# Cold-expert pipeline: the row-moving steps are redistributed over the pairs, with matching changes on the tensor, scalar and vector engines

A Trainium2 kernel in raw Bass, reviewed for correctness before it was run.

## The reference

~~~python
import numpy as np
import jax
import jax.numpy as jnp
def _softmax(x, axis=-1):
    return jax.nn.softmax(x, axis=axis)
def _gelu(x):
    return jax.nn.gelu(x, approximate=True)
def _silu(x):
    return jax.nn.silu(x)
def _sigmoid(x):
    return jax.nn.sigmoid(x)
def _layernorm(x, axis=-1, eps=1e-05):
    m = jnp.mean(x, axis=axis, keepdims=True)
    v = jnp.var(x, axis=axis, keepdims=True)
    return (x - m) / jnp.sqrt(v + eps)
def _scatter_add(tgt, idx, src, axis=0):
    return tgt.at[idx].add(src)
def _segment_sum(src, seg, n):
    return jax.ops.segment_sum(src, seg, n)
kernel_name = 'mk_gnn_ffn_d1_gnn_r64_720781'
def setup_inputs(seed: int=0):
    np.random.seed(seed)
    _w = jnp.asarray
    def _rec_inputs():
        import jax
        import jax.numpy as jnp
        _gk = jax.random.key(seed)
        x = -0.0003929 + 0.9999 * jax.random.normal(jax.random.fold_in(_gk, 1), (256, 1024), jnp.float32)
        src = jax.random.randint(jax.random.fold_in(_gk, 2), (8192,), 0, 256, jnp.int32)
        dst = jnp.minimum((256 * jax.random.uniform(jax.random.fold_in(_gk, 3), (8192,)) ** 2.0).astype(jnp.int32), 16383)
        _o = jnp.argsort(dst, stable=True)
        src = src[_o]
        dst = dst[_o]
        return (x, src, dst)
    x, src, dst = _rec_inputs()
    def _L0_gnn_setup():
        import jax, jax.numpy as jnp
        import numpy as np
        NH, NO = (64, 192)
        N = NH + NO
        E_HH, E_OO, E_HO = (128, 640, 256)
        E = E_HH + E_OO + E_HO
        D = 1024
        key = jax.random.key(seed)
        ks = jax.random.split(key, 12)
        w = lambda k, s: jax.random.normal(k, s, jnp.float32) * 0.02
        return {'n_f': jax.random.normal(ks[0], (N, D), jnp.float32), 'W_hh': w(ks[1], (2 * D, D)), 'b_hh': jnp.zeros((D,), jnp.float32), 'W_oo': w(ks[2], (2 * D, D)), 'b_oo': jnp.zeros((D,), jnp.float32), 'W_ho': w(ks[3], (2 * D, D)), 'b_ho': jnp.zeros((D,), jnp.float32), 'W_a': w(ks[4], (D, 1)), 'b_a': jnp.zeros((1,), jnp.float32), 'W_hn': w(ks[5], (2 * D, D)), 'b_hn': jnp.zeros((D,), jnp.float32), 'W_on': w(ks[6], (2 * D, D)), 'b_on': jnp.zeros((D,), jnp.float32), 'edge_src': jax.random.randint(ks[7], (E,), 0, N, jnp.int32), 'edge_dst': jax.random.randint(ks[8], (E,), 0, N, jnp.int32)}
    _L0_gnn_all = _L0_gnn_setup()
    _L0_gnn_in = {k: v for k, v in _L0_gnn_all.items() if k in ('W_hh', 'b_hh', 'W_oo', 'b_oo', 'W_ho', 'b_ho', 'W_a', 'b_a', 'W_hn', 'b_hn', 'W_on', 'b_on')}
    del _L0_gnn_all
    def _L0_ffn_setup():
        import jax, jax.numpy as jnp
        import numpy as np
        TOP_K = 4
        key = jax.random.key(seed)
        ks = jax.random.split(key, 5)
        B, T, D = (2, 1024, 1024)
        P, PD = (256, 32)
        return {'x': jax.random.normal(ks[0], (B, T, D), dtype=jnp.float32), 'hasher_w': jax.random.normal(ks[1], (PD, D), dtype=jnp.float32) * 0.03, 'keys': jax.random.normal(ks[2], (P, PD), dtype=jnp.float32) * 0.1, 'values_down': jax.random.normal(ks[3], (P, D, PD), dtype=jnp.float32) * 0.01, 'values_up': jax.random.normal(ks[4], (P, PD, D), dtype=jnp.float32) * 0.01, 'scale': jnp.full((1,), 0.1, dtype=jnp.float32)}
    _L0_ffn_all = _L0_ffn_setup()
    _L0_ffn_in = {k: v for k, v in _L0_ffn_all.items() if k in ('hasher_w', 'keys', 'values_down', 'values_up', 'scale')}
    del _L0_ffn_all
    return {'x': x, 'src': src, 'dst': dst, 'L0_gnn_W_hh': _L0_gnn_in['W_hh'], 'L0_gnn_b_hh': _L0_gnn_in['b_hh'], 'L0_gnn_W_oo': _L0_gnn_in['W_oo'], 'L0_gnn_b_oo': _L0_gnn_in['b_oo'], 'L0_gnn_W_ho': _L0_gnn_in['W_ho'], 'L0_gnn_b_ho': _L0_gnn_in['b_ho'], 'L0_gnn_W_a': _L0_gnn_in['W_a'], 'L0_gnn_b_a': _L0_gnn_in['b_a'], 'L0_gnn_W_hn': _L0_gnn_in['W_hn'], 'L0_gnn_b_hn': _L0_gnn_in['b_hn'], 'L0_gnn_W_on': _L0_gnn_in['W_on'], 'L0_gnn_b_on': _L0_gnn_in['b_on'], 'L0_ffn_hasher_w': _L0_ffn_in['hasher_w'], 'L0_ffn_keys': _L0_ffn_in['keys'], 'L0_ffn_values_down': _L0_ffn_in['values_down'], 'L0_ffn_values_up': _L0_ffn_in['values_up'], 'L0_ffn_scale': _L0_ffn_in['scale']}
def reference(x, src, dst, L0_gnn_W_hh, L0_gnn_b_hh, L0_gnn_W_oo, L0_gnn_b_oo, L0_gnn_W_ho, L0_gnn_b_ho, L0_gnn_W_a, L0_gnn_b_a, L0_gnn_W_hn, L0_gnn_b_hn, L0_gnn_W_on, L0_gnn_b_on, L0_ffn_hasher_w, L0_ffn_keys, L0_ffn_values_down, L0_ffn_values_up, L0_ffn_scale):
    import jax
    import jax.numpy as jnp
    def _L0_gnn_ref(n_f, W_hh, b_hh, W_oo, b_oo, W_ho, b_ho, W_a, b_a, W_hn, b_hn, W_on, b_on, edge_src, edge_dst):
        import jax, jax.numpy as jnp
        import numpy as np
        NH, NO = (64, 192)
        N = NH + NO
        E_HH, E_OO, E_HO = (128, 640, 256)
        E = E_HH + E_OO + E_HO
        D = 1024
        feat = jnp.concatenate([n_f[edge_src], n_f[edge_dst]], axis=1)
        e_hh = jax.nn.relu(feat[:E_HH] @ W_hh + b_hh)
        e_oo = jax.nn.relu(feat[E_HH:E_HH + E_OO] @ W_oo + b_oo)
        e_ho = jax.nn.relu(feat[E_HH + E_OO:] @ W_ho + b_ho)
        e_f = jnp.concatenate([e_hh, e_oo, e_ho], axis=0)
        logit = (e_f @ W_a + b_a)[:, 0]
        m = jax.lax.stop_gradient(jax.ops.segment_max(logit, edge_dst, num_segments=N))
        ex = jnp.exp(logit - m[edge_dst])
        den = jax.ops.segment_sum(ex, edge_dst, num_segments=N)
        alpha = ex / den[edge_dst]
        z_f = jax.ops.segment_sum(alpha[:, None] * n_f[edge_src], edge_dst, num_segments=N)
        nf2 = jnp.concatenate([n_f, z_f], axis=1)
        h_new = jax.nn.relu(nf2[:NH] @ W_hn + b_hn)
        o_new = jax.nn.relu(nf2[NH:] @ W_on + b_on)
        return jnp.concatenate([h_new, o_new], axis=0)
    def _L0_ffn_ref(x, hasher_w, keys, values_down, values_up, scale):
        import jax, jax.numpy as jnp
        import numpy as np
        TOP_K = 4
        h = jnp.einsum('btd,pd->btp', x, hasher_w)
        sim = jnp.einsum('btp,np->btn', h, keys)
        vals, idx = jax.lax.top_k(sim, TOP_K)
        w = jax.nn.softmax(vals, axis=-1)
        out = jnp.zeros_like(x)
        for k in range(TOP_K):
            ik = idx[..., k]
            vd = values_down[ik]
            vu = values_up[ik]
            proj = jax.nn.silu(jnp.einsum('btd,btdp->btp', x, vd))
            o = jnp.einsum('btp,btpd->btd', proj, vu)
            out = out + o * w[..., k:k + 1]
        return x + out * scale
    x = x + _L0_gnn_ref(_layernorm(x, axis=-1), L0_gnn_W_hh, L0_gnn_b_hh, L0_gnn_W_oo, L0_gnn_b_oo, L0_gnn_W_ho, L0_gnn_b_ho, L0_gnn_W_a, L0_gnn_b_a, L0_gnn_W_hn, L0_gnn_b_hn, L0_gnn_W_on, L0_gnn_b_on, src, dst)
    x = x + _L0_ffn_ref(_layernorm(x, axis=-1)[None], L0_ffn_hasher_w, L0_ffn_keys, L0_ffn_values_down, L0_ffn_values_up, L0_ffn_scale)[0]
    return x
_drawn_inputs = setup_inputs
def setup_inputs(seed=0):
    import zlib
    import numpy as np
    out = dict(_drawn_inputs(seed))
    spreads = {'L0_gnn_b_hh': (0.0, 2.0),
     'L0_gnn_b_oo': (0.0, 2.0),
     'L0_gnn_b_ho': (0.0, 2.0),
     'L0_gnn_b_hn': (0.0, 0.1),
     'L0_gnn_b_on': (0.0, 0.1)}
    factors = {'L0_gnn_W_hh': 64.0,
     'L0_gnn_W_oo': 40.526,
     'L0_ffn_hasher_w': 8.0,
     'L0_ffn_keys': 8.0,
     'L0_ffn_values_down': 8.0,
     'L0_ffn_values_up': 8.0}
    for name, (base, spread) in spreads.items():
        noise = np.random.default_rng([zlib.crc32(name.encode()), seed]).standard_normal(out[name].shape)
        drawn = base * np.exp(spread * noise) if base else spread * noise
        out[name] = jnp.asarray(drawn.astype(out[name].dtype))
    for name, factor in factors.items():
        out[name] = (out[name] * factor).astype(out[name].dtype)
    return out
~~~

## The kernel before

This version passed the check below.

Parts that the change does not touch are left out, as marked.

~~~python
from contextlib import ExitStack
import concourse.bass as bass
from concourse import mybir
from concourse.alu_op_type import AluOpType as ALU
F32 = mybir.dt.float32
F32R = mybir.dt.float32r
BF16 = mybir.dt.bfloat16
F16 = mybir.dt.float16
I32 = mybir.dt.int32
U32 = mybir.dt.uint32
ACT = mybir.ActivationFunctionType
RMAX = bass.bass_isa.ReduceOp.max
P = 128
N = 256
NT = N // P
D = 1024
C = D // P
HALF = 512
NH = 64
TURNED = 2 * N
TURNED_OWN = TURNED + P
E = 8192
ET = E // P
HEAD = 6
FIRST_TILE = [0, 1, HEAD]
JT = ET - HEAD
NBK = 16
WN = JT + NBK
MOST = WN - 1
COLS = HEAD + WN
IN_NF = 32
IN_RAW = 16
CHUNK = 4
REGS = 8
EARLY = 3
ROW_SETS = 4
COL_SETS = 6
ROW = 80
CHUNKS = (JT + CHUNK - 1) // CHUNK
STACK_BASE = (0, 64, 128, 192)
STACK_HI = (0, 64, 0, 64)
STACK_BLOCK = (0, 1, 2, 3)
PART = 16
ACT_WINDOWS = 48
PEN = 4
PIECES = 4
POOL_TURN = {28 + n: 14 + 2 * n for n in range(2 * PIECES)}
XP = 256
PD = 32
TOPK = 4
GX = 16
UNIT = 4096
WUNITS = 20
SLOT_W = WUNITS // 2
XT = XP // 2
PER = 12
TWINS = PER // 2
FIXED = GX // 2
HOTS = 3
HOT = HOTS * PER
FIRST_COLD = GX + HOT
COLD = (XP - FIRST_COLD) // PER
PAIRS = (COLD + 1) // 2
SLOTS = 64
PERW = PER * PD
BLK = PERW // P
SMALL = PERW * C
RAWS = 4
BATCHES = (PAIRS + 1) // 2
EPS = 1e-5
NEVER = -3.0e38
BLOCKS = GX * PD // P
def gnn_ffn(nc, x, src, dst, W_hh, b_hh, W_oo, b_oo, W_ho, b_ho, W_a, b_a, W_hn, b_hn, W_on, b_on,
            hasher_w, keys, values_down, values_up, scale, out):
    ctx = ExitStack()
    with ctx:
        def sb(name, shape, dt=F32, where=ctx):
            return where.enter_context(nc.sbuf_tensor(name, shape, dt))
        def sem(name):
            return ctx.enter_context(nc.semaphore(name))
# ... lines 81 to 192 left out
        def node_hot(w, count=1):
            kept, at = ((node_first, w) if w < IN_NF else (node_tail, w - IN_NF) if w < WN - IN_RAW
                        else (node_last, w - (WN - IN_RAW)))
            some = kept[:, at:at + count, :]
            return some[:, 0, :] if count == 1 else some
        pen_head = segall
        gap = segall[:].bitcast(F16)
# ... lines 200 to 251 left out
        ps = ctx.enter_context(nc.psum_tensor("ps", [P, 8 * HALF], F32))
# ... lines 253 to 379 left out
        xhi_moved = sem("xhi_moved")
        xhi_ready = sem("xhi_ready")
        xlo_moved = sem("xlo_moved")
        xlo_ready = sem("xlo_ready")
        lo_across = sem("lo_across")
        down_added = sem("down_added")
# ... lines 386 to 418 left out
        def sides(i):
            return range(min(2, COLD - 2 * i))
        units = [("hot down", 0), ("hot down", 1), ("hot up", 0)]
        for u in range(2, HOTS):
# ... lines 423 to 429 left out
        down_units = {n for n, (kind, _) in enumerate(units) if kind in ("hot down", "down")}
        def hot_down_unit(u):
            return unit_no["hot down", u]
        def hot_up_unit(u):
            return unit_no["hot up", u]
        def down_unit(i, a):
            return unit_no["down", 2 * i + a]
        def up_unit(i, a):
            return unit_no["up", 2 * i + a]
        def turn_of(n):
            return SLOT_W + 1 + n // 2
        def ring_half(t, n, j):
            if t is raw:
                flat = raw_ring[n % RAWS]
                if n in down_units:
                    return flat.rearrange("p (n c w) -> p c n w", n=PER, c=C)[:, 4 * j:4 * j + 4, :, :]
                return flat.rearrange("p (b h n) -> p b h n", b=BLK, h=2)[:, :, j, :]
            flat = t[:, n % 2, j * SMALL // 2:(j + 1) * SMALL // 2]
            return flat.rearrange("p (c n w) -> p c n w", c=4, n=PER) if n in down_units else\
                flat.rearrange("p (b n) -> p b n", b=BLK)
        def up_bank(i, a):
            return 4 if i == PAIRS - 1 else 6
        def sums_of(i, a):
            return (last_hi, last_lo) if i == PAIRS - 1 else (sum_hi, sum_lo)
        def cold_tiles(b):
            return min(4, COLD - 4 * b)
        def rows_hi(aT, c, t):
            return aT[:, c, NH:NH + P] if t == 0 else aT[:, c, N:N + P]
        def rows_lo(aT, c, t):
            if t:
                return aT[:, c, N + P:N + 2 * P]
            return aT[:, c, 2 * N:2 * N + P]
        def all_lo_first(aT, cs=slice(0, C)):
            return aT[:, cs, 0:N].rearrange("p c (a n) -> p c a n", n=NH)[:, :, 0:4:3, :]
        def halves(cn):
            return cn.rearrange("p c (a n) -> p c a n", n=NH)
        def table_pieces(h, t):
            return (slice(0, HALF), slice(HALF, D)) if h and t else (slice(0, D),)
        def pieces_before(k, h, t, n):
            return 10 * (k - 1) + 4 * h + 2 * (t + n)
        block = ctx.enter_context(nc.Block())
        @block.sync
        def _(sp):
            x_v = x.rearrange("(t p) n -> p t n", p=P)
            for t in range(NT):
                sp.dma_start(xt[:, t, :], x_v[:, t, :]).then_inc(x_loaded[t], 16)
            for u in range(WUNITS):
                s, n = u % 2, u // 2
                if u == 15:
# ... lines 479 to 505 left out
            for n, (kind, k) in enumerate(units):
                first = TWINS * k + (HOTS * TWINS if kind in ("down", "up") else 0)
                twins = nc.values_load_multi_w_load_instructions(
                    by_rank[0:1, first:first + TWINS], engines=[sp.engine], min_val=0, max_val=XT - 1,
                    skip_runtime_bounds_check_because="a permutation of the pairs of experts, from counted comparisons")[1]
                if n in (2, 3):
                    sp.wait_ge(lo_ready[n - 2], 2 * (SLOT_W + 1))
# ... lines 513 to 516 left out
                for q, twin in enumerate(twins):
                    if n in down_units:
                        to, of = down[:, q:q + 1, :, :], down_twins[:, bass.ds(twin, 1), :, :]
                    else:
                        to, of = up[q % 2:P:2, q // 2:q // 2 + 1, :], up_twins[:, bass.ds(twin, 1), :]
                    sp.dma_start(to, of).then_inc(raw_loaded[n % RAWS], 16)
# ... lines 523 to 529 left out
        def _(pool):
# ... lines 531 to 584 left out
            for n in range(CHUNKS):
                if n >= COL_SETS:
                    pool.wait_ge(permuted, n - COL_SETS + 1)
                for j in range(CHUNK * n, min(CHUNK * n + CHUNK, JT)):
                    last = nc.gpsimd.tensor_scalar(chunk_col[:, n % COL_SETS, j % CHUNK, 0:WN], iota16[:, 0:WN], keep[:, 2, j:j + 1],
                                                   keep[:, 0, j:j + 1], ALU.is_equal, ALU.mult)
# ... lines 591 to 654 left out
            def write_twice(i):
# ... lines 656 to 659 left out
                if i >= 2:
                    pool.wait_ge(put_turned, i - 1)
                count = len(sides(i))
                for t in range(NT):
                    last = nc.gpsimd.tensor_copy(pick_twice[:, i % 2, t, 0:count, :].rearrange("p j (k s) -> p j k s", k=2),
# ... lines 665 to 675 left out
        def _(act):
# ... lines 677 to 687 left out
            def hi(s, n, first=False, down=False, parts=(0, 1)):
                for j in parts:
                    act.wait_ge(loaded_late[s] if j and n < SLOT_W else loaded[s], 16 * n + 16)
                    if not first:
                        act.wait_ge(used[s], 2 * n + (j - 1))
# ... lines 693 to 733 left out
            def destination_columns(n):
                act.wait_ge(sorted_ready, 1)
                if n >= COL_SETS:
                    act.wait_ge(permuted, n - COL_SETS + 1)
                first, count = CHUNK * n, min(CHUNK, JT - CHUNK * n)
                if n:
                    act.wait_ge(dstcol_ready, n)
# ... lines 741 to 795 left out
            def window_columns(i):
                act.wait_ge(bcast_done, i + 1)
                if i:
                    act.wait_ge(onehot_ready, i)
                    act.wait_ge(hot_kept, i)
                else:
                    act.wait_ge(seg_done, HEAD)
                nc.scalar.activation(gap, bank(i % 2), ACT.Abs, bias=rel_neg[:, 0:1]).then_inc(gap_ready, 1)
# ... lines 804 to 890 left out
            def cold_silu(i):
                rows = slice(0, len(sides(i)) * SLOTS)
                act.wait_ge(down_added, 2 * i + len(sides(i)))
                nc.scalar.activation(act_g[rows, 0, 0:PERW], before_silu[rows, :], ACT.Silu).then_inc(silu_ready, 1)
            def gT_hi_part(g, to, turned_cols):
                act.wait_ge(gT_done, g + 1)
                nc.scalar.activation(to, turned_cols, ACT.Copy).then_inc(gThi_ready, 1)
            def cold_gT_hi(i):
                act.wait_ge(gT_done, 1 + HOTS + i + 1)
                some = slice(0, len(sides(i)))
                nc.scalar.activation(packed[i % 2][:, :, some, 0, :],
                                     bank(4)[:, 0:PERW].rearrange("p (b t s) -> p b t s", b=BLK, t=2)[:, :, some, :],
                                     ACT.Copy).then_inc(gThi_ready, 1)
            def x_hi_part(b, step):
                act.wait_ge(xhi_moved, 4 * b + step + 1)
                js = slice(0, cold_tiles(b))
                nc.scalar.activation(cold_x[b % 2][:, 2 * step:2 * step + 2, js, 0, :],
                                     bank(4).rearrange("p (c j s) -> p c j s", c=2, j=4)[:, :, js, :], ACT.Copy)\
                    .then_inc(xhi_ready, 1)
            def put_part(i):
                act.wait_ge(put_turned, i + 1)
                cols = len(sides(i)) * N
                nc.scalar.activation(put[:, i % 2, :, :].rearrange("p a n -> p (a n)")[:, 0:cols], bank(5)[:, 0:cols],
                                     ACT.Copy).then_inc(put_ready, 1)
# ... lines 915 to 936 left out
            ring_hi(5, (1,))
            ring_hi(6, (0,))
            gT_hi_part(3, gT_hi[:], bank(6, 2)[:, 0:2 * PERW])
            ring_hi(6, (1,))
            x_hi_part(0, 0)
            x_hi_part(0, 1)
            ring_hi(7, (0,))
            x_hi_part(0, 2)
            x_hi_part(0, 3)
            ring_hi(7, (1,))
            for i in range(PAIRS):
                nxt = [up_unit(i, a) for a in sides(i)] if i == PAIRS - 1 else [down_unit(i + 1, a) for a in sides(i + 1)]
                if i == 0:
                    send_across(0, 0)
                    ring_hi(nxt[0], (0,))
                    send_across(0, 1)
                    cold_silu(0)
                    ring_hi(nxt[0], (1,))
                    put_part(0)
                    cold_gT_hi(0)
                    x_hi_part(1, 0)
                    ring_hi(nxt[1], (0,))
                    x_hi_part(1, 1)
                    ring_hi(nxt[1], (1,))
                    continue
                ring_hi(up_unit(i - 1, 0), (0,))
                send_across(i, 0)
                ring_hi(up_unit(i - 1, 0), (1,))
                ring_hi(up_unit(i - 1, 1), (0,))
                if len(sides(i)) == 2:
                    send_across(i, 1)
                cold_silu(i)
                sum_hi_part(i - 1, 0, 0)
                sum_hi_part(i - 1, 0, 1)
                put_part(i)
                cold_gT_hi(i)
                ring_hi(up_unit(i - 1, 1), (1,))
                ring_hi(nxt[0], (0,))
                if i < PAIRS - 1:
                    x_hi_part(i // 2 + 1, 2 * (i % 2))
                ring_hi(nxt[0], (1,))
                sum_hi_part(i - 1, 1, 0)
                sum_hi_part(i - 1, 1, 1)
                if i < PAIRS - 1:
                    x_hi_part(i // 2 + 1, 2 * (i % 2) + 1)
                for n in nxt[1:]:
                    ring_hi(n)
            for a in sides(PAIRS - 1):
                for h in range(2):
                    sum_hi_part(PAIRS - 1, a, h)
        @block.vector
        def _(dve):
            links = [0]
            def link(ins):
                links[0] += 1
                ins.then_inc(chain, 1)
                dve.wait_ge(chain, links[0])
            def lo(s, n, down=False, parts=(0, 1)):
                for j in parts:
                    dve.wait_ge(hi_ready[s], 2 * n + (j + 1))
                    nc.vector.tensor_tensor(half(wlo, s, j, down), half(raw, s, j, down),
                                            half(whi, s, j, down).bitcast(F32), ALU.subtract)\
                        .then_inc(lo_ready[s], 1)
            def layer_norm(k, tiles, meanwhile=None):
                for t in tiles:
                    if k == 1:
                        dve.wait_ge(x_loaded[t], 16)
                    for j in range(2):
                        last = nc.vector.bn_stats(stats[:, t, j, :], xt[:, t, j * HALF:(j + 1) * HALF])
# ... lines 1006 to 1024 left out
            def turn_lo(k, t):
                dve.wait_ge(turned_hi, NT * k + t + 1)
                whole = turned_cn[k][t]
                at, to = ((NH, 2 * N), (N, N + P))[t] if k == 0 else (t * P, N + t * P)
                nc.vector.tensor_tensor(nT[:, :, to:to + P], whole, nT[:, :, at:at + P].bitcast(F32),
                                        ALU.subtract).then_inc(turned_lo, 1)
# ... lines 1031 to 1075 left out
            def places():
# ... lines 1077 to 1080 left out
                before = total[:]
                for n, step in enumerate((1, 2, 4, 8)):
                    now = windows[:, n % 2, :]
                    nc.vector.tensor_copy(now[:, 0:step], before[:, 0:step])
                    link(nc.vector.tensor_tensor(now[:, step:NBK], before[:, step:NBK], before[:, 0:NBK - step], ALU.add))
                    before = now
                link(nc.vector.tensor_tensor(bucket_first[:], before, total[:], ALU.subtract))
# ... lines 1088 to 1096 left out
            def window_rows():
                numbers = iota[:, 0:WN]
                kind, block = (t[:, 0:WN] for t in win_block)
                for o, ks in ((block, (4, 8, 12)), (kind, range(1, NBK))):
                    for k in ks:
                        first = bucket_first[:, k:k + 1]
                        if k == ks[0]:
                            link(nc.vector.tensor_scalar(o, numbers, first, None, ALU.is_ge))
                        else:
                            link(nc.vector.scalar_tensor_tensor(out=o, in0=numbers, scalar=first, in1=o,
                                                                op0=ALU.is_ge, op1=ALU.add))
# ... lines 1108 to 1116 left out
            def chunk_rows(n):
                dve.wait_ge(sorted_ready, 1)
                if n >= ROW_SETS:
                    dve.wait_ge(permuted, n - ROW_SETS + 1)
                for j in range(CHUNK * n, min(CHUNK * n + CHUNK, JT)):
                    last = nc.vector.tensor_scalar(chunk_row[:, n % ROW_SETS, j % CHUNK, :], iota16[:, 0:P], keep[:, 3, j:j + 1],
                                                   None, ALU.is_equal)
# ... lines 1124 to 1338 left out
            for t in range(NT):
                if t == 0:
                    dve.wait_ge(folded, 2)
                else:
                    dve.wait_ge(used[1], 2 * SLOT_W)
                nc.vector.scalar_tensor_tensor(out=xt[:, t, :], in0=bank(2 * t, 2), scalar=0.0,
# ... lines 1345 to 1404 left out
            def ranked_routes():
# ... lines 1406 to 1414 left out
                for k in range(TOPK):
                    for t in range(NT):
                        o = route if k == 0 else rtmp
                        last = nc.vector.tensor_scalar(o[:, t, cols], iota[:, cols], rank_k[:, t, k:k + 1],
                                                       tope[:, t, k:k + 1], ALU.is_equal, ALU.mult)
# ... lines 1420 to 1434 left out
            def cold_weights(n):
                dve.wait_ge(weights_moved, n + 1)
                for a in range(2):
                    some = slice(4 * n, 4 if n == 0 else (COLD + 1 - a) // 2)
                    count = some.stop - some.start
                    rows = slice(a * SLOTS, (a + 1) * SLOTS)
# ... lines 1441 to 1470 left out
            def cold_weigh(i):
                dve.wait_ge(silu_ready, 1 + HOTS + i + 1)
                count = len(sides(i)) * SLOTS
                to, of = interleaved(slice(0, count), 0)
                w = cold_route[0:count, i, :].rearrange("p (b m k) -> p m b k", b=BLK, m=2)
# ... lines 1476 to 1487 left out
            def cold_gT_lo(i):
                dve.wait_ge(gThi_ready, 1 + HOTS + i + 1)
                some = slice(0, len(sides(i)))
                both = packed[i % 2][:, :, some, :, :]
                nc.vector.tensor_tensor(both[:, :, :, 1, :],
                                        bank(4)[:, 0:PERW].rearrange("p (b t s) -> p b t s", b=BLK, t=2)[:, :, some, :],
                                        both[:, :, :, 0, :].bitcast(F32), ALU.subtract).then_inc(gTlo_ready, 1)
            def x_lo_part(b, step):
                dve.wait_ge(xlo_moved, 4 * b + step + 1)
                js = slice(0, cold_tiles(b))
                nc.vector.tensor_copy(cold_x[b % 2][:, 2 * step:2 * step + 2, js, 1, :],
                                      bank(5).rearrange("p (c j s) -> p c j s", c=2, j=4)[:, :, js, :]).then_inc(xlo_ready, 1)
            def sum_lo_part(i, a, h):
                dve.wait_ge(sumhi_ready, 4 * i + 2 * a + h + 1)
# ... lines 1502 to 1528 left out
            ring_lo(5, (1,))
            ring_lo(6, (0,))
            gT_lo_part(3, gT_lo[:], gT_hi[:], bank(6, 2)[:, 0:2 * PERW])
            ring_lo(6, (1,))
            x_lo_part(0, 0)
            x_lo_part(0, 1)
            ring_lo(7, (0,))
            x_lo_part(0, 2)
            x_lo_part(0, 3)
            ring_lo(7, (1,))
            for i in range(PAIRS):
                nxt = [up_unit(i, a) for a in sides(i)] if i == PAIRS - 1 else [down_unit(i + 1, a) for a in sides(i + 1)]
                if i == 0:
                    add_down(0, 0)
                    ring_lo(nxt[0], (0,))
                    add_down(0, 1)
                    cold_weigh(0)
                    ring_lo(nxt[0], (1,))
                    cold_gT_lo(0)
                    cold_weights(1)
                    x_lo_part(1, 0)
                    ring_lo(nxt[1], (0,))
                    x_lo_part(1, 1)
                    ring_lo(nxt[1], (1,))
                    continue
                ring_lo(up_unit(i - 1, 0), (0,))
                add_down(i, 0)
                ring_lo(up_unit(i - 1, 0), (1,))
                if len(sides(i)) == 2:
                    add_down(i, 1)
                ring_lo(up_unit(i - 1, 1), (0,))
                cold_weigh(i)
                sum_lo_part(i - 1, 0, 0)
                sum_lo_part(i - 1, 0, 1)
                cold_gT_lo(i)
                ring_lo(up_unit(i - 1, 1), (1,))
                ring_lo(nxt[0], (0,))
                if i < PAIRS - 1:
                    x_lo_part(i // 2 + 1, 2 * (i % 2))
                ring_lo(nxt[0], (1,))
                sum_lo_part(i - 1, 1, 0)
                sum_lo_part(i - 1, 1, 1)
                if i < PAIRS - 1:
                    x_lo_part(i // 2 + 1, 2 * (i % 2) + 1)
                for n in nxt[1:]:
                    ring_lo(n)
            for a in sides(PAIRS - 1):
                for h in range(2):
                    sum_lo_part(PAIRS - 1, a, h)
            dve.wait_ge(x3_ready, NT)
            for n in range(2 * NT):
                t, cols = n % 2, slice((n // 2) * HALF, (n // 2 + 1) * HALF)
                dve.wait_ge(summed, n + 1)
                nc.vector.scalar_tensor_tensor(out=xt[:, t, cols], in0=bank(2 * t + n // 2), scalar=scale_b[:, 0:1],
                                               in1=xt[:, t, cols], op0=ALU.mult, op1=ALU.add).then_inc(out_ready, 1)
        @block.tensor
        def _(pe):
            def transpose(o, i):
                k = i.shape[0]
                return nc.tensor.transpose(o, i, ident[0:k, 0:k])
            def turn(k, t):
                pe.wait_ge(norm_ready, k * NT + t + 1)
                for c in range(C):
                    last = transpose(turned_cn[k][t][:, c, :],
                                     nf[:, t, c * P:(c + 1) * P] if k == 0 else
                                     nf[:, t, :].rearrange("p (q c) -> p c q", c=C)[:, c, :])
                last.then_inc(turned, 1)
            pe.wait_ge(consts, 6)
# ... lines 1597 to 1622 left out
            def window_values(k, g, most):
                some = slice(g * REGS, min((g + 1) * REGS, WN))
                return nc.values_load_multi_w_load_instructions(
                    win_row[0:1, k, some], engines=[pe.engine], min_val=0, max_val=most,
# ... lines 1627 to 1636 left out
            def gather_head(i):
                q, oh = 2 * pair_of(i), ohx[:, i % 2, :, :]
                for side, tab in enumerate((tab_src, tab_dst)):
                    for n, b in enumerate(STACK_BLOCK):
                        for h in range(2):
                            if i == 1:
                                pe.wait_ge(tablo_ready, 4 * side + n + 1 + (2 * h if side and n > 1 else 0))
                            last = nc.tensor.matmul(bank(q + h), oh[:, 4 * side + b, :],
                                                    tab[:, b, h * HALF:(h + 1) * HALF],
# ... lines 1646 to 1664 left out
            def permute(n):
                pe.wait_ge(row_ready, n + 1)
                pe.wait_ge(srccol_ready, n + 1)
                pe.wait_ge(dstcol_ready, n + 1)
                for j in range(CHUNK * n, min(CHUNK * n + CHUNK, JT)):
                    last = nc.tensor.matmul(bank(3 if n < EARLY else 6)[:, 0:2 * WN], chunk_row[:, n % ROW_SETS, j % CHUNK, :],
                                            chunk_col[:, n % COL_SETS, j % CHUNK, :], start=j in (0, EARLY * CHUNK),
                                            stop=j in (EARLY * CHUNK - 1, JT - 1))
                last.then_inc(permuted, 1)
            def spread(i):
# ... lines 1675 to 1681 left out
                last.then_inc(bcast_done, 1)
            def between(k, h, c):
                if k == 1 and h == 0 and c == 1:
                    count_buckets()
# ... lines 1686 to 1697 left out
            def project(k, h):
# ... lines 1699 to 1710 left out
                def ready(c):
                    if c % 2 == 0:
                        pe.wait_ge(lo_ready[c // 4], 2 * (2 * k + h) + (c % 4) // 2 + 1)
                together = C if h == 0 else C // 2
                for c in range(together):
                    ready(c)
# ... lines 1717 to 1720 left out
                    if c % 2 == 1:
                        last.then_inc(used[c // 4], 1)
                    between(k, h, c)
                if h == 0:
                    return
# ... lines 1726 to 1771 left out
            for i in range(1, HEAD):
                pe.wait_ge(head_ready, i)
                if i < 3:
                    pe.wait_ge(headdst_pool, i)
                else:
                    pe.wait_ge(headdst_act, i - 2)
                if i == 2:
                    pe.wait_ge(part_out, 1)
                if i >= 4:
                    pe.wait_ge(dot_done, 2 if i == 4 else 4)
                gather_head(i)
                permute(EARLY - 1 + i)
# ... lines 1784 to 1878 left out
            def pair_windows(n):
                pe.wait_ge(oh_ready, n * REGS // PART + 1)
                pe.wait_ge(oh_act, min((n + 1) * REGS, ACT_WINDOWS))
                columns = window_values(3, n, 6 * N + 6 * NH)
                for w in range(n * REGS, min((n + 1) * REGS, MOST)):
                    nc.tensor.matmul(bank(4, 4)[0:NH, bass.ds(columns[w % REGS], 2 * NH)], oh_src[:, w, :],
                                     oh_dst[:, w, :, :], start=False, stop=False)
# ... lines 1886 to 1964 left out
            def hot_turn(u):
# ... lines 1966 to 1970 left out
                last.then_inc(gT_done, 1)
            def hot_up(u, between=None):
                n = hot_up_unit(u)
                pe.wait_ge(gTlo_ready, 2 + u)
                for k in range(2 * BLK):
# ... lines 1976 to 1981 left out
                    if k % BLK == BLK - 1:
                        last.then_inc(used[n % 2], 1)
                    if between and k % 2 == 1:
                        between(k // 2)
            def move_rows(b, step, i=None):
                count, tiles = 4 * b + step, cold_tiles(b)
                if step == 0:
                    pe.wait_ge(pick_ready, min(2 * b + 2, PAIRS))
                for parts, to, moved, evacuated in ((rows_hi2, 4, xhi_moved, xhi_ready), (rows_lo2, 5, xlo_moved, xlo_ready)):
                    if count:
                        pe.wait_ge(evacuated, count)
                    for k in range(2):
                        for t in range(NT):
                            last = nc.tensor.matmul(bank(to)[:, k * N:k * N + tiles * SLOTS], parts[t][:, 2 * step + k, :],
                                                    pick[:, t, 4 * b:4 * b + tiles, :].rearrange("p j s -> p (j s)"),
                                                    start=t == 0, stop=t == NT - 1)
                    last.then_inc(moved, 1)
            def move_weights(n):
                some = range(4 * n, 4 if n == 0 else PAIRS)
                pe.wait_ge(pick_ready, some.stop)
                for i in some:
                    count = len(sides(i))
                    o = bank(7)[0:count * SLOTS, XP + (i - 4 * n) * 2 * PER:XP + ((i - 4 * n) * 2 + count) * PER]
                    for t in range(NT):
                        theirs = route[:, t, FIRST_COLD:XP].rearrange("p (e j k) -> p j e k", j=COLD, k=2)
                        last = nc.tensor.matmul(o, pick[:, t, 2 * i:2 * i + count, :].rearrange("p j s -> p (j s)").bitcast(F32),
                                                theirs[:, 2 * i:2 * i + count, :, :], start=t == 0, stop=t == NT - 1)
                last.then_inc(weights_moved, 1)
            def turn_picks(i):
                pe.wait_ge(down_added, 2 * i + len(sides(i)))
                pe.wait_ge(twice_ready, i + 1)
                for a in sides(i):
                    for t in range(NT):
                        last = transpose(bank(5)[:, a * N + t * P:a * N + (t + 1) * P], pick_twice[:, i % 2, t, a, :])
                last.then_inc(put_turned, 1)
            def cold_down(i, a):
                n = down_unit(i, a)
                pe.wait_ge((xhi_ready, xlo_ready)[a], min(4 + 2 * i, 4 * BATCHES))
                pe.wait_ge(xlo_ready, 4 * (i // 2 + 1))
                for c in range(C):
                    if c % 4 == 0:
                        part_ready(n, c // 4)
                    rows = cold_x[i // 2 % 2][:, c, 2 * (i % 2) + a, :, :].rearrange("p a s -> p (a s)")
                    nc.tensor.matmul(bank(4 + a)[:, 0:PERW], rows, part_hi[n % 2][:, c, :], start=c == 0, stop=False)
                    last = nc.tensor.matmul(bank(4 + a)[:, 0:PERW], rows, part_lo[n % 2][:, c, :], start=False, stop=c == C - 1)
                    if c % 4 == 3:
                        last.then_inc(used[n % 2], 1)
            def cold_turn(i):
                pe.wait_ge(gw_ready, 1 + HOTS + i + 1)
                count = len(sides(i)) * SLOTS
                for b in range(BLK):
                    last = transpose(bank(4)[:, b * P:b * P + count], gw[0:count, 0, b * P:(b + 1) * P])
                last.then_inc(gT_done, 1)
            def cold_up(i, a):
                n = up_unit(i, a)
                pe.wait_ge(gTlo_ready, 1 + HOTS + i + 1)
                for h in range(2):
                    part_ready(n, h)
                    o = bank(up_bank(i, a) + h)
                    for b in range(BLK):
                        rows = packed[i % 2][:, b, a, :, :].rearrange("p a s -> p (a s)")
                        nc.tensor.matmul(o, rows, chunk_hi[n % 2][:, h * BLK + b, :], start=b == 0, stop=False)
                        last = nc.tensor.matmul(o, rows, chunk_lo[n % 2][:, h * BLK + b, :], start=False, stop=b == BLK - 1)
                    last.then_inc(used[n % 2], 1)
            def scatter(i, a):
                pe.wait_ge(put_ready, i + 1)
                for rows, ready in zip(sums_of(i, a), (sumhi_ready, sumlo_ready)):
                    for h in range(2):
                        pe.wait_ge(ready, 4 * i + 2 * a + h + 1)
                        for t in range(NT):
                            nc.tensor.matmul(bank(2 * t + h), put[:, i % 2, a, t_hi[t]], rows[:, h * HALF:(h + 1) * HALF],
                                             start=False, stop=False)
            turn(1, 0)
            pe.wait_ge(hash_loaded, 48)
            pe.wait_ge(x2_ready, 1)
            for c in range(C):
                transpose(bank(0)[:, c * PD:(c + 1) * PD], hash_w[:].rearrange("w (q c) -> w c q", c=C)[:, c, :])
            for t in range(NT):
                last = transpose(bank(0)[0:2 * PD, XP + t * P:XP + (t + 1) * P], keys_n[:, t, :])
            last.then_inc(hash_turned, 1)
            pe.wait_ge(turned_hi, NT + 1)
            for c in range(C):
                if c % 4 == 0:
                    pe.wait_ge(hi_ready[0], 2 * SLOT_W + c // 4 + 1)
                nc.tensor.matmul(bank(4), nT[:, c, t_hi[0]], down_hi[0][:, c, :], start=c == 0, stop=False)
            for c in range(C):
                if c % 4 == 0:
                    pe.wait_ge(lo_ready[0], 2 * SLOT_W + c // 4 + 1)
                if c == C // 2:
# ... lines 2071 to 2127 left out
            hot_up(1)
            pe.wait_ge(silu_ready, 4)
            hot_turn(2)
            pe.wait_ge(rowshi_ready, NT)
            pe.wait_ge(rowslo_ready, NT)
            move_rows(0, 0)
            hot_up(2, lambda b: move_rows(0, b + 1))
            for i in range(PAIRS):
                cold_down(i, 0)
                if i >= 2:
                    scatter(i - 2, 1)
                if len(sides(i)) == 2:
                    cold_down(i, 1)
                if i:
                    cold_up(i - 1, 0)
                else:
                    move_weights(1)
                turn_picks(i)
                cold_turn(i)
                if i:
                    scatter(i - 1, 0)
                if i < PAIRS - 1:
                    pe.wait_ge(gTlo_ready, 1 + HOTS + i + 1)
                    pe.wait_ge(put_ready, i + 1)
                    move_rows(i // 2 + 1, 2 * (i % 2))
                if i:
                    cold_up(i - 1, 1)
                if i < PAIRS - 1:
                    move_rows(i // 2 + 1, 2 * (i % 2) + 1)
            pe.wait_ge(put_ready, PAIRS)
            cold_up(PAIRS - 1, 0)
            scatter(PAIRS - 2, 1)
            for h in range(2):
                for rows, ready in ((last_hi, sumhi_ready), (last_lo, sumlo_ready)):
                    pe.wait_ge(ready, 4 * (PAIRS - 1) + h + 1)
                    for t in range(NT):
                        last = nc.tensor.matmul(bank(2 * t + h), put[:, (PAIRS - 1) % 2, 0, t_hi[t]],
                                                rows[:, h * HALF:(h + 1) * HALF], start=False, stop=rows is last_lo)
                        if rows is last_lo:
                            last.then_inc(summed, 1)
_INS = ['x', 'src', 'dst', 'L0_gnn_W_hh', 'L0_gnn_b_hh', 'L0_gnn_W_oo', 'L0_gnn_b_oo', 'L0_gnn_W_ho', 'L0_gnn_b_ho',
        'L0_gnn_W_a', 'L0_gnn_b_a', 'L0_gnn_W_hn', 'L0_gnn_b_hn', 'L0_gnn_W_on', 'L0_gnn_b_on', 'L0_ffn_hasher_w',
        'L0_ffn_keys', 'L0_ffn_values_down', 'L0_ffn_values_up', 'L0_ffn_scale']
def kernel(**inputs):
    import numpy as _np
    import concourse.bacc as _bacc
    from concourse import mybir as _mybir
    from concourse.bass_utils import run_bass_kernel_spmd as _run
    nc = _bacc.Bacc("TRN2", target_bir_lowering=False, num_devices=1)
    arrays, args = {}, []
    for name in _INS:
        a = _np.ascontiguousarray(inputs[name])
        arrays[f"in_{name}_dram"] = a
        args.append(nc.dram_tensor(f"in_{name}_dram", a.shape, _mybir.dt.from_np(a.dtype), kind="ExternalInput").ap())
    out = nc.dram_tensor("out_0_dram", (N, D), _mybir.dt.float32, kind="ExternalOutput").ap()
# ... lines 2183 to 2186 left out
~~~

## The change

The cold phase gathers token rows for the next batch of experts in four steps, which used to be split two and two over the even and odd pair of a batch. The new version does three steps in the even pair and one in the odd pair. It places the second step between the two halves of `cold_up`, so that the tensor engine has matmuls to run while the scalar and vector engines empty banks 4 and 5. `moves_of` and `moved_by` hold the schedule and its counts so that the three engines agree.

~~~diff
--- before.py
+++ after.py
@@ -1,5 +1,6 @@
 from contextlib import ExitStack
+from functools import partial
 import concourse.bass as bass
 from concourse import mybir
 from concourse.alu_op_type import AluOpType as ALU
 F32 = mybir.dt.float32
@@ -450,8 +451,12 @@
         def up_bank(i, a):
             return 4 if i == PAIRS - 1 else 6
         def sums_of(i, a):
             return (last_hi, last_lo) if i == PAIRS - 1 else (sum_hi, sum_lo)
+        def moves_of(i):
+            return ((0, 1, 2) if i % 2 == 0 else (3,)) if i < PAIRS - 1 else ()
+        def moved_by(i):
+            return min(4 + 2 * i + i % 2, 4 * BATCHES)
         def cold_tiles(b):
             return min(4, COLD - 4 * b)
         def rows_hi(aT, c, t):
             return aT[:, c, NH:NH + P] if t == 0 else aT[:, c, N:N + P]
@@ -957,8 +962,9 @@
                     x_hi_part(1, 0)
                     ring_hi(nxt[1], (0,))
                     x_hi_part(1, 1)
                     ring_hi(nxt[1], (1,))
+                    x_hi_part(1, 2)
                     continue
                 ring_hi(up_unit(i - 1, 0), (0,))
                 send_across(i, 0)
                 ring_hi(up_unit(i - 1, 0), (1,))
@@ -970,16 +976,18 @@
                 sum_hi_part(i - 1, 0, 1)
                 put_part(i)
                 cold_gT_hi(i)
                 ring_hi(up_unit(i - 1, 1), (1,))
+                if moves_of(i):
+                    x_hi_part(i // 2 + 1, moves_of(i)[0])
                 ring_hi(nxt[0], (0,))
-                if i < PAIRS - 1:
-                    x_hi_part(i // 2 + 1, 2 * (i % 2))
+                if len(moves_of(i)) > 1:
+                    x_hi_part(i // 2 + 1, 1)
                 ring_hi(nxt[0], (1,))
                 sum_hi_part(i - 1, 1, 0)
                 sum_hi_part(i - 1, 1, 1)
-                if i < PAIRS - 1:
-                    x_hi_part(i // 2 + 1, 2 * (i % 2) + 1)
+                if len(moves_of(i)) > 1:
+                    x_hi_part(i // 2 + 1, 2)
                 for n in nxt[1:]:
                     ring_hi(n)
             for a in sides(PAIRS - 1):
                 for h in range(2):
@@ -1549,8 +1557,9 @@
                     x_lo_part(1, 0)
                     ring_lo(nxt[1], (0,))
                     x_lo_part(1, 1)
                     ring_lo(nxt[1], (1,))
+                    x_lo_part(1, 2)
                     continue
                 ring_lo(up_unit(i - 1, 0), (0,))
                 add_down(i, 0)
                 ring_lo(up_unit(i - 1, 0), (1,))
@@ -1561,16 +1570,18 @@
                 sum_lo_part(i - 1, 0, 0)
                 sum_lo_part(i - 1, 0, 1)
                 cold_gT_lo(i)
                 ring_lo(up_unit(i - 1, 1), (1,))
+                if moves_of(i):
+                    x_lo_part(i // 2 + 1, moves_of(i)[0])
                 ring_lo(nxt[0], (0,))
-                if i < PAIRS - 1:
-                    x_lo_part(i // 2 + 1, 2 * (i % 2))
+                if len(moves_of(i)) > 1:
+                    x_lo_part(i // 2 + 1, 1)
                 ring_lo(nxt[0], (1,))
                 sum_lo_part(i - 1, 1, 0)
                 sum_lo_part(i - 1, 1, 1)
-                if i < PAIRS - 1:
-                    x_lo_part(i // 2 + 1, 2 * (i % 2) + 1)
+                if len(moves_of(i)) > 1:
+                    x_lo_part(i // 2 + 1, 2)
                 for n in nxt[1:]:
                     ring_lo(n)
             for a in sides(PAIRS - 1):
                 for h in range(2):
@@ -2015,9 +2026,9 @@
                         last = transpose(bank(5)[:, a * N + t * P:a * N + (t + 1) * P], pick_twice[:, i % 2, t, a, :])
                 last.then_inc(put_turned, 1)
             def cold_down(i, a):
                 n = down_unit(i, a)
-                pe.wait_ge((xhi_ready, xlo_ready)[a], min(4 + 2 * i, 4 * BATCHES))
+                pe.wait_ge((xhi_ready, xlo_ready)[a], moved_by(i))
                 pe.wait_ge(xlo_ready, 4 * (i // 2 + 1))
                 for c in range(C):
                     if c % 4 == 0:
                         part_ready(n, c // 4)
@@ -2031,9 +2042,9 @@
                 count = len(sides(i)) * SLOTS
                 for b in range(BLK):
                     last = transpose(bank(4)[:, b * P:b * P + count], gw[0:count, 0, b * P:(b + 1) * P])
                 last.then_inc(gT_done, 1)
-            def cold_up(i, a):
+            def cold_up(i, a, between=()):
                 n = up_unit(i, a)
                 pe.wait_ge(gTlo_ready, 1 + HOTS + i + 1)
                 for h in range(2):
                     part_ready(n, h)
@@ -2042,8 +2053,11 @@
                         rows = packed[i % 2][:, b, a, :, :].rearrange("p a s -> p (a s)")
                         nc.tensor.matmul(o, rows, chunk_hi[n % 2][:, h * BLK + b, :], start=b == 0, stop=False)
                         last = nc.tensor.matmul(o, rows, chunk_lo[n % 2][:, h * BLK + b, :], start=False, stop=b == BLK - 1)
                     last.then_inc(used[n % 2], 1)
+                    if h == 0:
+                        for work in between:
+                            work()
             def scatter(i, a):
                 pe.wait_ge(put_ready, i + 1)
                 for rows, ready in zip(sums_of(i, a), (sumhi_ready, sumlo_ready)):
                     for h in range(2):
@@ -2148,13 +2162,14 @@
                     scatter(i - 1, 0)
                 if i < PAIRS - 1:
                     pe.wait_ge(gTlo_ready, 1 + HOTS + i + 1)
                     pe.wait_ge(put_ready, i + 1)
-                    move_rows(i // 2 + 1, 2 * (i % 2))
+                    move_rows(i // 2 + 1, moves_of(i)[0])
+                more = [partial(move_rows, i // 2 + 1, step) for step in moves_of(i)[1:2]]
                 if i:
-                    cold_up(i - 1, 1)
-                if i < PAIRS - 1:
-                    move_rows(i // 2 + 1, 2 * (i % 2) + 1)
+                    cold_up(i - 1, 1, more)
+                for step in moves_of(i)[1 if i == 0 else 2:]:
+                    move_rows(i // 2 + 1, step)
             pe.wait_ge(put_ready, PAIRS)
             cold_up(PAIRS - 1, 0)
             scatter(PAIRS - 2, 1)
             for h in range(2):
~~~

## The check

The check is the build for the chip, then a run in the instruction-level simulator with its race detector on. The run must end, and the outputs must be finite and agree with the reference within bounds. The ways it can end:

A. it passes
B. a data race: two accesses to the same memory (SBUF, PSUM or DRAM) that nothing orders, a PSUM bank conflict among them
C. a semaphore race: a wait that different increments can meet, or an increment or clear that is not ordered with a wait and can change what the wait sees
D. deadlock or hang: instructions wait on each other for ever, whether the build finds the cycle, the simulator stops, or the run times out
E. NaN or inf turns up in an output or on the way
F. wrong values: finite, but they differ from the reference by more than the check allows
G. a read of memory that was never written or still holds another tile's data, or an access out of bounds
H. the build refuses the kernel: no space, an operand or instruction that the hardware rules do not allow, or a check of the builder such as low-precision accumulation
I. the chip stops the program with an error

## The review, before the run

The constants give COLD = 17, PAIRS = 9, BATCHES = 5. `sides(i)` has two entries up to pair 7 and one for pair 8.

**Steps issued.** Pair 0 calls step 0, skips `cold_up`, then runs `moves_of(0)[1:]`, which is steps 1 and 2. Pairs 2, 4 and 6 run step 0, step 1 through `more`, and step 2 from the `[2:]` slice. Odd pairs run step 3 only, and pair 8 runs none. Batches 1 to 4 each get steps 0 to 3 in order, 20 moves with batch 0, so `count = 4 * b + step` equals the number of earlier moves. The scalar and vector streams list the same steps: (0,1,2) in the special case for pair 0, one under `if moves_of(i)`, two under `len(moves_of(i)) > 1`.

**Counts in `cold_down`.** `moved_by` gives 4, 7, 8, 11, 12, 15, 16, 19, 20 for pairs 0 to 8. The moves issued before each pair are exactly those numbers. So bank 4 (side 0, `xhi_ready`) and bank 5 (side 1, `xlo_ready`) are emptied before `cold_down` overwrites them. All of batch `i // 2` is present as well, since `moved_by(i)` is at least `4 * (i // 2 + 1)` and the second wait covers the low parts. Without the `i % 2` term, the third move would still be in its bank at an odd pair; the term is there.

**Banks 4 and 5 within a pair.** `cold_turn` and `turn_picks` fill them. The first move comes after waits on `gTlo_ready` and `put_ready`, so DVE has finished bank 4 and ACT bank 5. Each later move waits for `evacuated` at `count`. For pair 8, `cold_up(8, 0)` uses banks 4 and 5 after `gTlo_ready` 13 and `put_ready` 9.

**The move inside `cold_up`.** It runs only in pairs 2, 4 and 6, where `up_bank` is 6, so its banks are disjoint from 4 and 5. The bank 6 group has already had its `stop`, and bank 7 opens afterwards.

**Deadlock.** This deserves the most work. With the visible unit order, pair i, from 1 to 7, uses units 4i+4 to 4i+7, and `nxt` starts at 4i+8. The inner move waits for `x_hi_part(b, 0)` and `x_lo_part(b, 0)`. Ahead of these is the second half of unit 4i+7, which needs only `cold_down(i, 1)` consumed. That is earlier on PE. Next, `ring_hi(nxt[0], (0,))` needs `cold_up(i-1, 0)`, also earlier, and `x_hi_part(b, 1)` needs the inner move itself.

The second half of `cold_up(i-1, 1)` needs the second half of unit 4i+7, already converted before `x_hi_part(b, 0)`. Step 2 waits for evacuation 4b+2, which ACT and DVE reach before their sum parts. Those sum parts need `cold_up`, which PE issues before step 2. `ring_hi(nxt[1])` comes last and needs `cold_up(i-1, 1)`. No cycle appears.

**`cold_x` reuse.** Batch b overwrites batch b-2, last read in `cold_down(2b-3, 1)`. Its first move is issued in pair 2b-2, later on PE, and evacuation waits on `xhi_moved` or `xlo_moved`. Odd-pair step 3 writes the buffer not being read.

**Other buffers.** `sum_hi`, `sum_lo`, `put` and `packed` keep their order against `scatter` and `cold_up`. Bank 7 after `move_weights(1)` is protected: `cold_down(1, 1)` waits for `xlo_ready` 7, which follows `cold_weights(1)` on DVE.

**Python, layout and numerics.** `[1 if i == 0 else 2:]` parses as intended, and `partial` binds `step` by value. Shapes and arithmetic are unchanged. `pick_ready` is still waited for at step 0, in the same place.

**Least trust.** Hidden code is the remaining risk. Storage aliased with chunks 4 and 5 of `cold_x[1]` would now be written in pair 0 instead of pair 1, and a hidden local named `partial` would break the build. Nothing shown suggests either.

Chances: A 92%, B 2.5%, C 0.5%, D 2.5%, E 0.3%, F 1%, G 0.4%, H 0.7%, I 0.1%.

Forecast: A

## The result

The version passed the check. It also gave the right result on a Trainium2 chip.

## Which parts matter

Each of these was run through the same check:

- the change without its part at lines 961 to 976 (from `continue`) of the kernel before: deadlocked ("DeadlockException: Deadlock detected! / simulate(): machine quiescent with 21 timeline(s) still parked — deadlock: /   core 0 I-10417: parked on SemWait { wait: SyncWait { sync_type: semaphore, id: 228, ant_name: Some("xhi_ready"), wait_mode: sem_ge_imm, wait_value: Some(7), wait_reg: None }, receive_overhead_ns: 12 }")

## Why

Banks 4 and 5 are shared by the row moves, `cold_down`, `cold_turn` and `turn_picks`. A reuse that follows a row move depends on PE, ACT and DVE agreeing on how many moves have been issued and emptied.

**The new wait in `cold_down`.** `moved_by(i)` gives 4, 7, 8, 11, 12, 15, 16, 19, 20 for pairs 0 to 8. On PE, `move_rows` has been called exactly that often before each pair: four times for batch 0, then three times in each even pair and once in each odd pair up to pair 7. `pe.wait_ge((xhi_ready, xlo_ready)[a], moved_by(i))` therefore holds `cold_down` off bank 4 + a until the last move there has been copied out. Without the `i % 2` term, pair 1 would wait for 6 while the seventh move could still be unread in the bank. That slip was not run.

**The matching copies on ACT, which the run decides.** With the part at lines 961 to 976 left out, ACT ends pair 0 with `x_hi_part(1, 0)` and `x_hi_part(1, 1)`, so `xhi_ready` stands at 4 + 2 = 6.

- PE has by then issued steps 0, 1 and 2 of batch 1 in pair 0, since step 2 needs only a count of 6. It then reaches `cold_down(1, 0)`, which waits for 7.
- The only call that could give 7 is the old `x_hi_part(i // 2 + 1, 2 * (i % 2))`, which is `x_hi_part(1, 2)` in pair 1. On ACT it stands after `put_part(1)`.
- `put_part(1)` waits for `put_turned` to reach 2. That comes from `turn_picks(1)`, which on PE follows `cold_down(1, 0)`.

So PE waits for a copy that ACT has placed behind PE's own later work. The message shows this wait, `xhi_ready` with value 7. `move_rows(1, 3)` would also wait for 7, but it stands later on PE and is not reached. In the full change, `x_hi_part(1, 2)` stands at the end of ACT's pair 0, ahead of everything in pair 1 that needs `cold_down(1, 0)`.

**The same boundary at later pairs.** In pairs 2, 4 and 6, `x_hi_part(i // 2 + 1, 2)` comes after the sum parts, still inside the even pair. What precedes it on ACT depends on `cold_up(i - 1, 1)` and on moves that PE issues in the same pair. The next pair's `cold_down` then finds 4b + 3. DVE carries the same list with `x_lo_part`.

**The move inside `cold_up`.** In pairs 2, 4 and 6 step 1 runs after half `h == 0`, whose last matmul has `stop=b == BLK - 1`. The unit being read belongs to pair i - 1, so `up_bank` is 6 and the halves use banks 6 and 7, while the move writes 4 and 5. The move waits for 4b + 1, which is `x_hi_part(b, 0)`. ACT issues that after the second half of `up_unit(i - 1, 1)`, whose ring buffer was last read by `cold_down(i, 1)`, earlier on PE.

**First move of a pair.** The waits on `gTlo_ready` and `put_ready` were kept, so banks 4 and 5 have been read before `move_rows` overwrites them.

**`cold_x`.** Batch b overwrites batch b - 2, last read by `cold_down` in pair 2b - 3. The first move of batch b is in pair 2b - 2, and each copy waits for its move. An odd pair's step 3 writes the buffer that the pair is not reading.

**Not settled.** No run without the DVE part, without `moved_by`, or with the inner move placed elsewhere is shown. The ACT wait that held the failing run is not named: `send_across` is called earlier in pair 1 and may have stopped ACT before `put_part(1)`. Whether the new order is faster is not shown either.

## On a chip

A simulator pass alone leaves open how accesses to banks 4 to 7 meet under real timing; the Trainium skill's PSUM page states that colliding reads can return wrong data, near the edge of the overlap even without an error. Here the reported right result on a Trainium2 chip supports the ordering, though it says nothing about speed.

## The review in hindsight

The forecast was right. The step that decided it was matching the moves issued on PE with `moved_by`, 4, 7, 8 and so on to 20, and then placing the copies on ACT and DVE among PE's work.

One gap is real. The deadlock paragraph follows the inner move and "Step 2 waits for evacuation 4b+2", but never follows the wait for 4b + 3 in the next odd pair's `cold_down` back to `x_hi_part(b, 2)`. That is the edge the run without lines 961 to 976 broke, at `xhi_ready` 7. The review listed pair 0's three copies only as agreeing with PE, without saying that the third must stand before ACT's pair 1. `put_part(1)` waiting on `put_turned` shows it by reading.

The phrase "With the visible unit order" also claims a little much, since part of the `units` list is left out and the order has to be inferred from the ring calls.

## What to carry to other kernels

When a change moves work between loop trips on one engine and raises a wait count to match, find on the other engine the exact call that supplies the new count. Check that nothing ahead of that call needs work standing behind the raised wait. Equal totals would not be enough. In the run with part left out ACT's total falls short as well, 16 copies against 20 moves, but the wait in the message is for 7, and the call that would have given 7 was still in the code, one trip too late. Look first at a special-cased first trip, where the added call is easy to leave out.
